# A change to a kernel

A Trainium2 kernel in raw Bass. Each change is traced through the code before it is run; then its result is given, and at the end why.

## The inputs

From the reference program:

~~~python
kernel_name = 'mk_seq_preln_d1_jaxref_r8_61decb'
_drawn_inputs = setup_inputs
def setup_inputs(seed: int=0):
    np.random.seed(seed)
    _w = jnp.asarray
    def _L0_attn_setup():
        import jax, jax.numpy as jnp
        import numpy as np
        import math
        NH, NKV, D = (32, 8, 128)
        def _alibi_slopes(n):
            cp2 = 2 ** math.floor(math.log2(n))
            base = 2.0 ** (-8.0 / cp2)
            slopes = base ** np.arange(1, cp2 + 1, dtype=np.float32)
            if cp2 != n:
                extra_base = 2.0 ** (-4.0 / cp2)
                extra = extra_base ** np.arange(1, 1 + 2 * (n - cp2), 2, dtype=np.float32)
                slopes = np.concatenate([slopes, extra])
            return slopes.astype(np.float32)
        key = jax.random.key(seed)
        k1, k2, k3 = jax.random.split(key, 3)
        B, S, H = (4, 128, 512)
        qkv_out = NH * D + 2 * NKV * D
        return {'hidden_states': jax.random.normal(k1, (B, S, H), jnp.float32) * 0.02, 'w_qkv': jax.random.normal(k2, (H, qkv_out), jnp.float32) * 0.02, 'w_o': jax.random.normal(k3, (NH * D, H), jnp.float32) * 0.02}
    _L0_attn_in = _L0_attn_setup()
    def _L0_ffn_setup():
        import jax, jax.numpy as jnp
        import numpy as np
        IN_F = 512
        OUT_F = 512
        N_CLUSTERS = 64
        THRESHOLD = 0.01
        TEMPERATURE = 0.1
        BATCH, SEQ = (4, 256)
        key = jax.random.key(seed)
        k1, k2, k3, k4, k5 = jax.random.split(key, 5)
        s = 1.0 / np.sqrt(IN_F)
        return {'input': jax.random.normal(k1, (BATCH, SEQ, IN_F), dtype=jnp.float32), 'weight': jax.random.normal(k2, (OUT_F, IN_F), dtype=jnp.float32) * s, 'bias': jax.random.uniform(k3, (OUT_F,), dtype=jnp.float32, minval=-s, maxval=s), 'centroids': jax.random.normal(k4, (N_CLUSTERS, IN_F), dtype=jnp.float32) * s, 'assignments': jax.random.randint(k5, (OUT_F,), 0, N_CLUSTERS, dtype=jnp.int32)}
    _L0_ffn_in = _L0_ffn_setup()
    _d = {'L0_attn_hidden_states': _L0_attn_in['hidden_states'], 'L0_attn_w_qkv': _L0_attn_in['w_qkv'], 'L0_attn_w_o': _L0_attn_in['w_o'], 'L0_ffn_weight': _L0_ffn_in['weight'], 'L0_ffn_bias': _L0_ffn_in['bias'], 'L0_ffn_centroids': _L0_ffn_in['centroids'], 'L0_ffn_assignments': _L0_ffn_in['assignments']}
    _x0 = _d['L0_attn_hidden_states']
    _d['L0_attn_hidden_states'] = jax.random.normal(jax.random.fold_in(jax.random.key(seed), 1), (8, 256, 512), dtype=_x0.dtype)
    del _x0
    return _d
def setup_inputs(seed=0):
    import zlib
    import numpy as np
    out = dict(_drawn_inputs(seed))
    spreads = {}
    factors = {'L0_ffn_bias': 3.354}
    for name, (base, spread) in spreads.items():
        noise = np.random.default_rng([zlib.crc32(name.encode()), seed]).standard_normal(out[name].shape)
        drawn = base * np.exp(spread * noise) if base else spread * noise
        out[name] = jnp.asarray(drawn.astype(out[name].dtype))
    for name, factor in factors.items():
        out[name] = (out[name] * factor).astype(out[name].dtype)
    return out
~~~

## The kernel

This version passes the check below. Parts that the changes do not touch are left out, as marked.

~~~python
from contextlib import ExitStack
import concourse.bass as bass
from concourse import mybir
ALU = mybir.AluOpType
ACT = mybir.ActivationFunctionType
F32 = mybir.dt.float32
F32R = mybir.dt.float32r
BF16 = mybir.dt.bfloat16
I32 = mybir.dt.int32
AX_X = mybir.AxisListType.X
P = 128
BATCH, SEQ, HID = 8, 256, 512
# ... lines 13 to 16 left out
NC = HID // P
UT = 512
QUADS = TOK // UT
TPQ = UT // P
# ... lines 21 to 36 left out
QTILES = 4
# ... lines 38 to 50 left out
def build(nc, x_in, w_qkv, w_o, w_ffn, b_ffn, cents, assign, out):
    ctx = ExitStack()
    with ctx:
# ... lines 54 to 57 left out
        acc = sb("acc", [P, TILES * HID], F32)
# ... lines 59 to 106 left out
        xa_hi = sb("xa_hi", [P, NC, UT], F32R, ffn)
        xa_lo = sb("xa_lo", [P, NC, UT], F32R, ffn)
        raws = ExitStack()
        w_raw = sb("w_raw", [P, NC, HID], F32, raws)
        c_raw = sb("c_raw", [CLUSTERS, HID], F32, raws)
        raws.close()
        xb_hi = sb("xb_hi", [P, NC, UT], F32R, ffn)
        xb_lo = sb("xb_lo", [P, NC, UT], F32R, ffn)
        wT_hi = sb("wT_hi", [P, NC, HID], F32R, ffn)
        wT_lo = sb("wT_lo", [P, NC, HID], F32R, ffn)
        selected = sb("selected", [P, TILES * HID], F32, ffn)
        cT = sb("cT", [P, NC, 2, CLUSTERS], F32R, ffn)
# ... lines 119 to 133 left out
        first_loaded = [sem(f"first_loaded{c}") for c in range(NC)]
        first_o_loaded = sem("first_o_loaded")
        w_loaded = [sem(f"w_loaded{c}") for c in range(NC)]
# ... lines 137 to 161 left out
        wo_mm = sem("wo_mm")
# ... lines 163 to 191 left out
        ln_step = sem("ln_step")
# ... lines 193 to 209 left out
        added = sem("added")
# ... lines 211 to 220 left out
        LAST = UNITS - 1
# ... lines 222 to 272 left out
        def raw_chunk(g, c):
            if isinstance(g, int) and g == 0:
                at = (QUADS - 1) * TPQ * HID
                return acc[:, at:at + QKV_W] if c == NC - 1 else raw[:, (0, 2, 1)[c], :]
# ... lines 277 to 334 left out
        def _(sp):
# ... lines 336 to 346 left out
            for c in range(NC):
# ... lines 348 to 403 left out
        def _(pool):
# ... lines 405 to 476 left out
            def body(g, k, prepare=False):
# ... lines 478 to 523 left out
                if new_group:
                    pool.wait_ge(wo_mm, u * QTILES + QTILES)
# ... lines 526 to 594 left out
        def _(act):
            act.sem_inc(pT_hi_done, CHUNKS)
            act.sem_inc(oT_hi_done, QTILES)
            act.sem_inc(cl_exp_done, 1)
            def ln_root(L):
                act.wait_ge(var_ready, L + 1)
                act.activation(rs[:, 1, :], rs[:, 0, :], ACT.Sqrt).then_inc(std_ready, 1)
# ... lines 602 to 681 left out
            def v_hi_part(u):
                act.wait_ge(v_in, u * 16 + 16)
                act.wait_ge(pv_mm, u * CHUNKS + CHUNKS)
                act.activation(v_hi[:].rearrange("p t (a e) -> p a t e", a=P // BLK),
                               vT[:].rearrange("p (a t e) -> p a t e", a=P // BLK, t=TPQ), ACT.Copy).then_inc(v_hi_done, 1)
            def ln_hi(L, j):
                act.wait_ge(ln_mm, L * TPQ + j + 1)
                act.activation(ffn_x(L - QUADS)[0][:, :, j * P:(j + 1) * P],
                               ps[:, ln_bank(L, j), :].rearrange("p (c t) -> p c t", c=NC), ACT.Copy).then_inc(ln_hi_done, 1)
            def w_ffn_hi(t):
                act.wait_ge(wT_mm, t + 1)
                if t < NC:
                    act.activation(wT_hi[:, :, t * P:(t + 1) * P], ps[:, WT_BANKS[t], :].rearrange("p (c t) -> p c t", c=NC),
                                   ACT.Copy).then_inc(wT_hi_done, 1)
                else:
                    act.activation(cT[:, :, 0, :], ps[:, WT_BANKS[NC], 0:NC * CLUSTERS].rearrange("p (c n) -> p c n", c=NC),
                                   ACT.Copy).then_inc(wT_hi_done, 1)
            def copy_logits(p):
                act.wait_ge(v_lo_done, UNITS)
                act.wait_ge(logitT_mm, p + 1)
                act.activation(logitT[:], ps[:, LOGIT_BANK, :], ACT.Copy).then_inc(logitT_copied, 1)
            def cluster_exps(p):
                act.wait_ge(cl_max_done, p + 1)
                for j in range(TPQ):
                    at = slice(j * CLUSTERS, (j + 1) * CLUSTERS)
                    ins = act.activation(cl_exp[:, at], ps[:, LOGIT_BANK, at], ACT.Exp,
                                         bias=cl_bias[:, j:j + 1], scale=INV_TEMP, accum_out=cl_sum[:, j:j + 1])
                ins.then_inc(cl_exp_done, 1)
            def scaled_bias(p):
                act.wait_ge(hits_done, p + 1)
                for j in range(TPQ):
                    act.activation(selected[:, rows(p, j, 1)], bias_bc[:], ACT.Copy,
                                   scale=selects(p)[:, j:j + 1]).then_inc(late_scaled, 1)
            def body(g, k, prepare=False):
                u = g * QUADS + k
                attn = not is_first(u)
                front = isinstance(u, int) and u < QUADS - 1
                last = isinstance(u, int) and u == LAST
                late = not isinstance(u, int) or u >= QUADS - 1
                def back(part):
                    if late and not last:
                        load_x(u, (k + 1) % QUADS, part)
                def prep(*steps):
                    for n in steps if prepare else ():
                        w_hi_part(g + 1, 0, n)
                keep(u, True)
                keep(u, False)
                if attn:
                    pT_hi_part(u, 0)
                    exps(u - 1, SCORE_BANKS - 2)
                    exps(u - 1, SCORE_BANKS - 1)
                    pT_hi_part(u, 1)
                    normalise(u - 1, 3)
                back(0)
                k_hi(u, 1, FIRST, 1)
                q_hi(u, 2, FIRST, 0, 1)
                prep(0, 1)
                if attn:
                    oT_hi_part(u, 0)
                    pT_hi_part(u, 2)
                back(1)
                if front:
                    ln_root(u + 1)
                prep(2, 3)
                if attn:
                    pT_hi_part(u, 3)
                q_hi(u, 9, FIRST, 1, 0)
                if last:
                    ln_root(4)
                k_hi(u, 11, SECOND, 0)
                q_hi(u, 12, SECOND, 0, 0)
                if attn:
                    oT_hi_part(u, 1)
                    pT_hi_part(u, 4)
                q_hi(u, 14, KEPT, 1, 1)
                back(2)
                if attn:
                    pT_hi_part(u, 5)
                    oT_hi_part(u, 2)
                prep(4, 5, 6)
                exps(u, 0)
                if attn:
                    oT_hi_part(u, 3)
                if front:
                    x_hi_parts(u + 1)
                exps(u, 1)
                if prepare:
                    w_hi_part(g + 1, 1, 0)
                if front:
                    t_hi_parts(u + 1)
                exps(u, 2)
                normalise(u, 0)
                if last:
                    for t in range(NC):
# ... lines 776 to 795 stand in the diff
            w_hi_part(0, 0, 0)
            w_hi_part(0, 1, 0)
            w_hi_part(0, 0, 1)
            w_hi_part(0, 1, 1)
            x_hi_parts(0)
            for n in (2, 3):
                for c in range(2):
                    w_hi_part(0, c, n)
            t_hi_parts(0, 0, 2)
            for n in (4, 5, 6):
                for c in range(2):
                    w_hi_part(0, c, n)
            t_hi_parts(0, 2, 4)
            for k in range(QUADS):
                body(0, k, k == QUADS - 1)
            with act.Fori(1, NKV - 1) as g:
                for k in range(QUADS):
                    body(g, k, k == QUADS - 1)
# ... lines 814 to 848 stand in the diff
        @block.vector
        def _(dve):
            steps = [0]
            def step(ins):
                steps[0] += 1
                ins.then_inc(dve_step, 1)
                dve.wait_ge(dve_step, steps[0])
            dve.sem_inc(oT_lo_done, QTILES)
            dve.sem_inc(added, QTILES)
            def ln_stats_of(L, quad, j):
                ins = dve.bn_stats(stats[:, j, :], acc[:, rows(quad, j, 1)])
                if j == ln_order(L)[-1]:
                    ins.then_inc(ln_step, 1)
            def ln_var(L):
                dve.wait_ge(ln_step, L * LN_STEPS + 1)
                dve.sem_inc(dve_marks, 1)
                for j in range(TPQ):
                    ins = dve.bn_aggr(meanvar[:, j, :], stats[:, j, :])
                ins.then_inc(ln_step, 1)
                dve.wait_ge(ln_step, L * LN_STEPS + 2)
                dve.tensor_scalar(rs[:, 0, :], meanvar[:, :, 1], LN_EPS, None, ALU.add).then_inc(var_ready, 1)
            def ln_scale(L):
                n = [2]
                def chained(ins):
                    n[0] += 1
                    ins.then_inc(ln_step, 1)
                    dve.wait_ge(ln_step, L * LN_STEPS + n[0])
                dve.wait_ge(std_ready, L + 1)
                chained(dve.reciprocal(rs[:, 2, :], rs[:, 1, :]))
                chained(dve.tensor_tensor(rs[:, 3, :], rs[:, 2, :], rs[:, 0, :], ALU.mult))
                chained(dve.scalar_tensor_tensor(rs[:, 4, :], rs[:, 3, :], -0.5, rs[:, 2, :], ALU.mult, ALU.mult))
                chained(dve.scalar_tensor_tensor(rs[:, 5, :], rs[:, 4, :], 1.5, rs[:, 2, :], ALU.add, ALU.mult))
                assert n[0] == LN_STEPS
            def ln_apply(L, j, quad):
                if L == 1:
                    dve.wait_ge(w_lo_done, W_PARTS)
                elif 1 < L < QUADS:
                    dve.wait_ge(ln_mm, L * TPQ)
                elif L >= QUADS:
                    dve.wait_ge(step_mm, STEP_PARTS * UNITS)
                dve.tensor_scalar(ln_tile(L, j), acc[:, rows(quad, j, 1)], meanvar[:, j, 0:1], rs[:, 5, j:j + 1],
                                  ALU.subtract, ALU.mult).then_inc(ln_ready, 1)
            def ln_lo(L, j):
                hi, lo = ffn_x(L - QUADS)
                at = slice(j * P, (j + 1) * P)
                dve.wait_ge(ln_hi_done, (L - QUADS) * TPQ + j + 1)
                dve.tensor_tensor(lo[:, :, at], ps[:, ln_bank(L, j), :].rearrange("p (c t) -> p c t", c=NC),
                                  hi[:, :, at].bitcast(F32), ALU.subtract).then_inc(ln_lo_done, 1)
            def x_lo_b1(L, h):
                dve.wait_ge(x_hi_done, X_HIS * L + h + 1)
                part = xr[:, 0:2, :, :, h * P:(h + 1) * P]
                dve.tensor_tensor(part[:, :, 1, :, :], ps[:, ln_bank(L, 2 + h), :].rearrange("p (s c t) -> p s c t", s=2, c=2),
                                  part[:, :, 0, :, :].bitcast(F32), ALU.subtract).then_inc(x_lo_done, 1)
            def x_lo_b2(L):
                dve.wait_ge(x_hi_done, X_HIS * L + 4)
                dve.tensor_tensor(by_half(xr[:, 5, 1, :, :]), halves(x_blocks(L, False), 1),
                                  by_half(xr[:, 5, 0, :, :]).bitcast(F32), ALU.subtract).then_inc(x_lo_done, 1)
            def x_sums(L, t):
                first, second = x_blocks(L, False), x_blocks(L, True)
                if t == T1:
                    dve.wait_ge(x_hi_done, X_HIS * L + 4)
                if t == T2:
                    dve.wait_ge(t_sum, 4 * L + 1)
                if t == T4:
                    dve.wait_ge(t_sum, 4 * L + 2)
                    if L > 0:
                        dve.wait_ge(t_lo_done, 4 * L - 4 + 2)
                in0, in1 = {T1: (by_half(x_sum(L, B12)), halves(second, 0)),
                            T2: (halves(first, 1), by_half(x_sum(L, T1))),
                            T3: (halves(first, 1), by_half(x_sum(L, B12))),
                            T4: (halves(second, 1), by_half(x_sum(L, T2)))}[t]
                dve.tensor_tensor(by_half(x_sum(L, t)), in0, in1, ALU.subtract).then_inc(t_sum, 1)
            def t_lo(i):
                t = X_ORDER[i]
                dve.wait_ge(x_hi_done, 4 + i + 1)
                dve.tensor_tensor(xr[:, X_SLOT[t], 1, :, :], x_sum(0, t), xr[:, X_SLOT[t], 0, :, :].bitcast(F32),
# ... lines 925 to 982 left out
            def turn(v, c):
                b, qt, kt, blocks = chunk_blocks(c)
                dve.wait_ge(probs_ready, v * PAIRS + 2 * b + qt + 1)
                if c == CHUNKS - 1:
                    dve.wait_ge(pv_mm, v * CHUNKS + CHUNKS + 1)
                elif c == 0:
                    dve.wait_ge(pv_mm, v * CHUNKS + CHUNKS)
                else:
                    dve.wait_ge(pv_mm, v * CHUNKS + c + 1)
                if qt == 0:
                    source = prob[:, 0, :].rearrange("p (h k) -> p h k", h=HPG)
                else:
                    source = prob[:, 1:3, :].rearrange("p t (e k) -> p (t e) k", e=2)[:, :, kt * P:(kt + 1) * P]
                dve.transpose(whole_slot(c).rearrange("p (j h c) -> p h j c", h=HPG, c=BLK),
                              source.rearrange("p h (j c) -> p h j c", c=BLK)).then_inc(p_turned, 1)
            def oT_lo_part(u, k):
                dve.wait_ge(oT_hi_done, u * QTILES + k + 1)
                dve.tensor_tensor(oT_view(oT_lo, k), pv_view(k), oT_view(oT_hi, k).bitcast(F32),
                                  ALU.subtract).then_inc(oT_lo_done, 1)
            def add_out(u, quad, k):
                dve.wait_ge(wo_mm, u * QTILES + k + 1)
                at = rows(quad, k, 1)
                dve.tensor_tensor(acc[:, at], ps[:, out_bank(u, k), :], acc[:, at], ALU.add).then_inc(added, 1)
# ... lines 1006 to 1025 left out
            def invert_sums(u, pair):
                dve.wait_ge(exp_done, u * SCORE_BANKS + 2 * pair + 2)
                at = slice(pair * HPG, (pair + 1) * HPG)
                dve.reciprocal(rinv[:, at], rowsum[:, at]).then_inc(rinv_done, 1)
            def w_ffn_lo(t):
                dve.wait_ge(wT_hi_done, t + 1)
                if t < NC:
                    dve.tensor_tensor(wT_lo[:, :, t * P:(t + 1) * P], ps[:, WT_BANKS[t], :].rearrange("p (c t) -> p c t", c=NC),
                                      wT_hi[:, :, t * P:(t + 1) * P].bitcast(F32), ALU.subtract).then_inc(wT_lo_done, 1)
                else:
                    dve.tensor_tensor(cT[:, :, 1, :], ps[:, WT_BANKS[NC], 0:NC * CLUSTERS].rearrange("p (c n) -> p c n", c=NC),
                                      cT[:, :, 0, :].bitcast(F32), ALU.subtract).then_inc(wT_lo_done, 1)
# ... lines 1038 to 1059 left out
            def dense_part(p, j):
                n = p * TPQ + j
                at = rows(p, j, 1)
                dve.wait_ge(dense_mm, n + 1)
                dve.wait_ge(bias_added, n + 1)
                dve.scalar_tensor_tensor(selected[:, at], ps[:, dense_bank(n), :], selects(p)[:, j:j + 1], selected[:, at],
                                         ALU.mult, ALU.add).then_inc(dense_out, 1)
            def body(g, k, prepare=False):
                u = g * QUADS + k
                quad = (k + QUADS - 1) % QUADS
                attn = not is_first(u)
                front = isinstance(u, int) and u < QUADS - 1
                last = isinstance(u, int) and u == LAST
                if attn:
                    turn(u - 1, 3)
                combine(u, 1, True)
                combine(u, 1, False)
                if attn:
                    invert_sums(u - 1, 3)
                combine(u, 2, True)
                combine(u, 2, False)
                if attn:
                    turn(u - 1, 4)
                    turn(u - 1, 5)
                combine(u, 3, True)
                combine(u, 3, False)
                if prepare:
                    w_partials(g + 1, 0)
                if attn:
                    oT_lo_part(u, 0)
                if front:
                    if k == 0:
                        set_up()
                    dve.wait_ge(x_loaded[u + 1], 16)
                    for j in ln_order(u + 1):
                        ln_stats_of(u + 1, u + 1, j)
                    ln_var(u + 1)
                if last:
                    for j in range(TPQ):
                        ln_stats_of(4, 0, j)
                    ln_var(4)
                combine(u, 4, True)
                combine(u, 4, False)
                turn_v(u, 0)
                if front:
                    ln_scale(u + 1)
                if last:
                    ln_scale(4)
                combine(u, 5, True)
                combine(u, 5, False)
                if attn:
                    oT_lo_part(u, 1)
                if front:
                    for j in ln_order(u + 1):
                        ln_apply(u + 1, j, u + 1)
                combine(u, 6, True)
                combine(u, 6, False)
                turn_v(u, 1)
                if attn:
                    oT_lo_part(u, 2)
                    add_out(u, quad, 0)
                add_bias(u, g, 0)
                add_bias(u, g, 1)
                if attn:
                    oT_lo_part(u, 3)
                    add_out(u, quad, 1)
                if front:
                    for h in range(2):
                        x_lo_b1(u + 1, h)
                    x_lo_b2(u + 1)
                    x_sums(u + 1, T1)
                    x_sums(u + 1, T2)
                    x_sums(u + 1, T3)
                if last:
                    for j in range(TPQ):
                        ln_apply(4, j, 0)
                add_bias(u, g, 2)
                add_bias(u, g, 3)
                invert_sums(u, 0)
                if front:
                    x_sums(u + 1, T4)
                if last:
                    for t in range(NC):
                        w_ffn_lo(t)
                if attn:
                    add_out(u, quad, 2)
                turn(u, 0)
# ... lines 1147 to 1163 stand in the diff
                add_bias(u, g, 7)
            def set_up():
                dve.wait_ge(ffn_consts, 3)
                dve.wait_ge(assign_loaded, 16)
                assigned = acc[0:CLUSTERS, rows(QUADS - 1, TPQ - 1, 1)]
                step(dve.tensor_copy(assigned, assigned.bitcast(I32)))
                dve.tensor_scalar(onehot[:], assigned, cluster_id[:], None, ALU.is_equal).then_inc(onehot_ready, 1)
                dve.wait_ge(dist_sqrt, 1)
                step(dve.reciprocal(bias[:, 1, :], bias[:, 0, :]))
                step(dve.tensor_tensor(bias[:, 2, :], bias[:, 1, :], dist[:], ALU.mult))
                step(dve.tensor_tensor(bias[:, 3, :], bias[:, 2, :], bias[:, 0, :], ALU.add))
                dve.tensor_scalar(dist[:], bias[:, 3, :], -0.5 / SCALE, None, ALU.mult).then_inc(dist_ready, 1)
            for j in ln_order(0):
                dve.wait_ge(tile_loaded[j], 16)
                ln_stats_of(0, 0, j)
            ln_var(0)
            ln_scale(0)
            for j in ln_order(0):
                ln_apply(0, j, 0)
            w_partials(0, 0)
            w_partials(0, 1)
            for h in range(2):
                x_lo_b1(0, h)
            x_sums(0, T1)
            x_sums(0, T2)
            x_sums(0, T3)
            x_lo_b2(0)
            x_sums(0, T4)
            for i in range(4):
                t_lo(i)
            for k in range(QUADS):
                body(0, k, k == QUADS - 1)
            with dve.Fori(1, NKV - 1) as g:
                for k in range(QUADS):
                    body(g, k, k == QUADS - 1)
            for k in range(QUADS):
                body(NKV - 1, k)
            u = UNITS
            def finish(t, n):
                at = slice(t * HID, (t + n) * HID)
                mask = ps[:, MASK_BANK, :].bitcast(I32).rearrange("p (a n) -> p a n", a=1).broadcast_to([P, n, HID])
                dve.wait_ge(dense_out, t + n)
                dve.copy_predicated(acc[:, at].rearrange("p (t n) -> p t n", t=n), mask,
                                    selected[:, at].rearrange("p (t n) -> p t n", t=n)).then_inc(final, n)
            def ln_begin(L, quad):
                for j in range(TPQ):
                    ln_stats_of(L, quad, j)
                ln_var(L)
            def ln_rest(L, quad):
# ... lines 1213 to 1256 stand in the diff
            cluster_hits(3)
            dve.tensor_reduce(any_hit[:], quad_hits[:].rearrange("p (q c) -> p c q", c=CLUSTERS), AX_X,
                              ALU.max).then_inc(any_ready, 1)
            dense_part(2, 2)
            dve.wait_ge(sel_mm, 1)
            dve.tensor_scalar(cluster_sel[:], ps[0:CLUSTERS, PV[0], 0:P], 0.0, None, ALU.is_gt).then_inc(csel_ready, 1)
            dense_part(2, 3)
            dve.wait_ge(sel_mm, 2)
            finish(0, 4)
            dense_part(3, 0)
            finish(4, 4)
            dense_part(3, 1)
            finish(8, 4)
            dense_part(3, 2)
            finish(12, 2)
            finish(14, 1)
            dense_part(3, 3)
            finish(15, 1)
        @block.tensor
        def _(pe):
            def three_pass(dst, terms, start, stop):
                n = 3 * len(terms)
                m = 0
                for (l_hi, l_lo), (r_hi, r_lo) in terms:
                    for l, r in ((l_hi, r_hi), (l_hi, r_lo), (l_lo, r_hi)):
                        ins = pe.matmul(dst, l, r, start=start and m == 0, stop=stop and m == n - 1)
                        m += 1
                return ins
            pe.sem_inc(pv_mm, CHUNKS)
            pe.sem_inc(wo_mm, QTILES)
            pe.wait_ge(ident_ready, 1)
            def keep_busy(n):
                for _ in range(n):
                    pe.transpose(ps[:, PJ[0], 0:P], ident[:], ident[:])
            keep_busy(36)
            def ln_transpose(L, s):
                j = ln_order(L)[s]
                pe.wait_ge(ln_ready, L * TPQ + s + 1)
                for c in range(NC):
                    ins = pe.transpose(ps[:, ln_bank(L, j), c * P:(c + 1) * P], ln_tile(L, j)[:, c * P:(c + 1) * P], ident[:])
                ins.then_inc(ln_mm, 1)
            def wait_operands(g, u, n):
                pe.wait_ge(w_lo_done, w_lo_count(g, n))
                if is_first(u):
                    pe.wait_ge(x_lo_done, (2, 2, 4, 5, 6, 6, 7)[n])
                elif isinstance(u, int) and u < QUADS:
                    if n in (2, 3, 4, 6):
                        pe.wait_ge(t_lo_done, 4 * (u - 1) + {2: 1, 3: 2, 4: 3, 6: 4}[n])
                    else:
                        pe.wait_ge(x_lo_done, 7 + 3 * (u - 1) + 3)
                        pe.wait_ge(t_sum, 4 * u + 3)
                elif n in (0, 2, 4):
                    pe.wait_ge(x_back[n // 2], u * 16 - 16 * (QUADS - 1))
            def wait_bank(u, n, a):
                kv = a == KV
                if n == 0:
                    if not is_first(u):
                        if u is not None and isinstance(u, int) and u == 1 and not kv:
                            pe.wait_ge(scores_biased, (6, 5)[a])
                        pe.wait_ge(added, u * QTILES - QTILES + {KV: 2, 1: 3, 0: 4}[a])
                elif n == 1:
                    if is_first(u):
                        if not kv:
                            pe.wait_ge(x_lo_done, 3)
                            pe.wait_ge(t_sum, 3)
                    elif not kv:
                        pe.wait_ge(scores_biased, u * SCORE_BANKS - 1 + a)
                elif n == 2:
                    pe.wait_ge(copied, u * 2 + (1 if kv else 2))
                else:
                    pe.wait_ge(combined, u * COMBINED + {3: (2, 1), 4: (4, 3), 5: (6, 5), 6: (10, 8)}[n][kv])
            def project_step(g, u, n):
                wait_operands(g, u, n)
                for m, a in enumerate((KV, 1, 0) if n == 0 else (KV, 0, 1)):
                    wait_bank(u, n, a)
                    terms = [((w_hi[:, n, c, a, :], w_lo[:, n, c, a, :]), (xr[:, n, 0, c, :], xr[:, n, 1, c, :]))
                             for c in range(2)]
# ... lines 1334 to 1336 left out
            def apply_v(u, c):
                b, qt, kt, _ = chunk_blocks(c)
                k = 2 * b + qt
                pe.wait_ge(pT_lo_done, u * CHUNKS + c + 1)
                if kt == 0:
                    pe.wait_ge(oT_lo_done, u * QTILES + k - 1)
                t = 2 * b + kt
                three_pass(ps[:, PV[k % 2], :], [((v_hi[:, t, :], v_lo[:, t, :]), (pT_hi[:, c % 2, :], ring_slot(c)))],
                           kt == 0, kt == qt).then_inc(pv_mm, 1)
            def project_out(u, k):
                pe.wait_ge(oT_lo_done, u * QTILES + k + 1)
                terms = [((oT_hi[:, k % 3, h * P:(h + 1) * P], oT_lo[:, k % 3, h * P:(h + 1) * P]),
                          (wo_hi[:, h, :], wo_lo[:, h, :])) for h in range(HPG)]
                three_pass(ps[:, out_bank(u, k), :], terms, True, True).then_inc(wo_mm, 1)
# ... lines 1351 to 1369 left out
            def transpose_weights(t):
                for c in range(NC):
                    if t < NC:
# ... lines 1373 to 1377 left out
            def cluster_logits(p):
                pe.wait_ge(ln_lo_done, p * TPQ + TPQ)
                pe.wait_ge(cl_exp_done, p + 1)
                for c in range(NC):
                    for n, x in enumerate(ffn_x(p)):
                        ins = pe.matmul(ps[:, LOGIT_BANK, :], cT[:, c, :, :], x[:, c, :], start=c == n == 0, stop=c == NC - 1 and n == 1)
# ... lines 1384 to 1390 left out
            def dense(p, j):
                at = slice(j * P, (j + 1) * P)
                n = p * TPQ + j
                if n >= 2:
                    pe.wait_ge(dense_out, n - 1)
                x_hi, x_lo = ffn_x(p)
                terms = [((x_hi[:, c, at], x_lo[:, c, at]), (wT_hi[:, c, :], wT_lo[:, c, :])) for c in range(NC)]
                three_pass(ps[:, dense_bank(n), :], terms, True, True).then_inc(dense_mm, 1)
            def body(g, k):
                u = g * QUADS + k
                attn = not is_first(u)
                front = isinstance(u, int) and u < QUADS - 1
                last = isinstance(u, int) and u == LAST
                for n in range(STEPS):
                    project_step(g, u, n)
                    if attn and n >= 3:
                        if n == 3:
                            pe.wait_ge(v_lo_done, u)
                            if isinstance(u, int) and u < QUADS:
                                pe.wait_ge(t_sum, 4 * u + 4)
                        apply_v(u, n - 3)
                early_scores = k == 1
                if early_scores:
                    pe.wait_ge(combined, u * COMBINED + 12)
                    pe.wait_ge(qk_lo_done, u * QK_LOS + 5)
                    scores(u, 0)
                    scores(u, 1)
                if attn:
                    pe.wait_ge(combined, u * COMBINED + 11)
                    pe.wait_ge(wo_ready, g + (1 if k else 0))
                    project_out(u, 0)
                    apply_v(u, CHUNKS - 2)
                if not early_scores:
                    pe.wait_ge(combined, u * COMBINED + 12)
                    pe.wait_ge(qk_lo_done, u * QK_LOS + 5)
                    scores(u, 0)
                    scores(u, 1)
                if attn:
                    pe.wait_ge(combined, u * COMBINED + 13)
                    project_out(u, 1)
                    apply_v(u, CHUNKS - 1)
                pe.wait_ge(combined, u * COMBINED + 14)
                scores(u, 2)
                scores(u, 3)
                if front:
                    if attn:
                        pe.wait_ge(oT_lo_done, u * QTILES + QTILES)
                        pe.wait_ge(added, u * QTILES + 2)
                    for s in range(TPQ):
                        ln_transpose(u + 1, s)
                if last:
                    pe.wait_ge(wc_loaded, 32)
                    pe.wait_ge(oT_lo_done, u * QTILES + QTILES)
                    pe.wait_ge(added, u * QTILES + 2)
                    for t in range(NC):
                        transpose_weights(t)
                if attn:
                    project_out(u, 2)
                pe.wait_ge(qk_lo_done, u * QK_LOS + 6)
                scores(u, 4)
                scores(u, 5)
                if last:
                    for j in range(TPQ):
                        pe.wait_ge(wT_lo_done, j + 1)
                        ln_transpose(QUADS, j)
                    pe.wait_ge(added, u * QTILES + 3)
                    transpose_weights(NC)
                if attn:
                    project_out(u, 3)
                scores(u, 6)
                scores(u, 7)
            for s in range(TPQ):
                ln_transpose(0, s)
            keep_busy(16)
            for k in range(QUADS):
                body(0, k)
            with pe.Fori(1, NKV - 1) as g:
                for k in range(QUADS):
                    body(g, k)
# ... lines 1470 to 1518 stand in the diff
            transpose_logits(3)
            dense(2, 3)
            dense(3, 0)
            pe.wait_ge(any_ready, 1)
            pe.matmul(ps[0:CLUSTERS, PV[0], 0:P], any_hit[:], ones[:], start=True, stop=True).then_inc(sel_mm, 1)
            dense(3, 1)
            pe.wait_ge(csel_ready, 1)
            pe.wait_ge(onehot_ready, 1)
            pe.wait_ge(added, u * QTILES + QTILES)
            pe.matmul(ps[:, MASK_BANK, :], cluster_sel[:], onehot[:], start=True, stop=True).then_inc(sel_mm, 1)
            dense(3, 2)
            dense(3, 3)
_INS = ['L0_attn_hidden_states', 'L0_attn_w_qkv', 'L0_attn_w_o', 'L0_ffn_weight', 'L0_ffn_bias', 'L0_ffn_centroids',
        'L0_ffn_assignments']
def kernel(**inputs):
    import numpy as np
    import concourse.bacc as bacc
    from concourse.bass_utils import run_bass_kernel_spmd
    nc = bacc.Bacc("TRN2", target_bir_lowering=False, num_devices=1)
    arrays, args = {}, []
    for name in _INS:
        a = np.ascontiguousarray(inputs[name])
        if name == 'L0_attn_hidden_states':
            a = a.reshape(TOK, HID)
        arrays[f"in_{name}"] = a
        args.append(nc.dram_tensor(f"in_{name}", a.shape, mybir.dt.from_np(a.dtype), kind="ExternalInput").ap())
    args.append(nc.dram_tensor("out", [TOK, HID], F32, kind="ExternalOutput").ap())
    build(nc, *args)
    r = run_bass_kernel_spmd(nc, [arrays], core_ids=[0])
    return r.results[0]["out"].reshape(BATCH, SEQ, HID)
~~~

## The check

Each version is built for the chip and then run in the instruction-level simulator with its race detector on. The run must end, and the outputs must be finite and agree with the reference within bounds. A version can fail by a data race, a semaphore race, a deadlock, NaN or inf, wrong values, a read of memory that it has not written, or a refusal by the build. The simulator fills memory that was never written with NaN and refuses most reads of bytes that still belong to an earlier tile. The race detector takes semaphore waits and drains, with what follows from them, as order. Queue order serves between TensorE's matmuls and transposes, except in the row-tile case below; on another engine it does not order a compute instruction's write after an earlier compute instruction's read, whatever the distance. It also counts as data races, when nothing orders them, two engines on one PSUM bank and 32-partition quadrant, reads included; two matmuls from different row tiles of one tiling mode into one bank and quadrant; and two Pool instructions in which different Q7 cores both read or both write the same 16 partitions, the cores being counted from each operand's start partition. A wait on an engine's compute instruction covers its earlier compute instructions. Most reads of SBUF or PSUM bytes last written under another tensor's name are refused, padding included.

## Change 1, to the kernel above

~~~diff
--- before.py
+++ after.py
@@ -776,20 +776,24 @@
                         w_ffn_hi(t)
                 exps(u, 3)
                 normalise(u, 1)
-                v_hi_part(u)
+                if last:
+                    for j in range(TPQ):
+                        ln_hi(4, j)
+                else:
+                    v_hi_part(u)
                 if prepare:
                     w_hi_part(g + 1, 1, 1)
                     w_hi_part(g + 1, 1, 6)
                 exps(u, 4)
                 exps(u, 5)
+                if last:
+                    w_ffn_hi(NC)
                 normalise(u, 2)
                 if prepare:
                     for n in range(2, STEPS - 1):
                         w_hi_part(g + 1, 1, n)
                 if last:
-                    for j in range(TPQ):
-                        ln_hi(4, j)
-                    w_ffn_hi(NC)
+                    v_hi_part(u)
             act.wait_ge(dist_sq, 1)
             act.activation(bias[:, 0, :], dist[:], ACT.Sqrt).then_inc(dist_sqrt, 1)
             ln_root(0)
@@ -814,35 +818,38 @@
             for k in range(QUADS):
                 body(NKV - 1, k)
             u = UNITS
+            def ln_hi_pair(L, half):
+                ln_hi(L, 2 * half)
+                ln_hi(L, 2 * half + 1)
             pT_hi_part(u, 0)
             exps(u - 1, 6)
             exps(u - 1, 7)
+            copy_logits(0)
             normalise(u - 1, 3)
             pT_hi_part(u, 1)
-            copy_logits(0)
+            cluster_exps(0)
             ln_root(5)
-            cluster_exps(0)
-            for j in range(TPQ):
-                ln_hi(5, j)
+            ln_hi_pair(5, 0)
             oT_hi_part(u, 0)
             pT_hi_part(u, 2)
+            ln_hi_pair(5, 1)
             pT_hi_part(u, 3)
             oT_hi_part(u, 1)
+            ln_root(6)
             copy_logits(1)
             pT_hi_part(u, 4)
             oT_hi_part(u, 2)
-            ln_root(6)
             cluster_exps(1)
             pT_hi_part(u, 5)
-            for j in range(TPQ):
-                ln_hi(6, j)
+            ln_hi_pair(6, 0)
+            ln_hi_pair(6, 1)
             oT_hi_part(u, 3)
             copy_logits(2)
             cluster_exps(2)
             scaled_bias(2)
             ln_root(7)
-            for j in range(TPQ):
-                ln_hi(7, j)
+            ln_hi_pair(7, 0)
+            ln_hi_pair(7, 1)
             copy_logits(3)
             cluster_exps(3)
             scaled_bias(3)
@@ -1147,17 +1154,16 @@
                 add_bias(u, g, 4)
                 invert_sums(u, 1)
                 add_bias(u, g, 5)
+                if last:
+                    for j in range(TPQ):
+                        ln_lo(4, j)
                 if attn:
                     add_out(u, quad, 3)
+                if last:
+                    w_ffn_lo(NC)
                 turn(u, 1)
                 turn(u, 2)
-                if last:
-                    invert_sums(u, 2)
-                    for j in range(TPQ):
-                        ln_lo(4, j)
-                    w_ffn_lo(NC)
-                if not last:
-                    invert_sums(u, 2)
+                invert_sums(u, 2)
                 if prepare:
                     w_partials(g + 1, 1)
                 add_bias(u, g, 6)
@@ -1213,44 +1219,52 @@
                 ln_scale(L)
                 for j in range(TPQ):
                     ln_apply(L, j, quad)
-            def ln_lows(L):
-                for j in range(TPQ):
-                    ln_lo(L, j)
+            def ln_low_pair(L, half):
+                ln_lo(L, 2 * half)
+                ln_lo(L, 2 * half + 1)
             turn(u - 1, 3)
+            ln_begin(5, 1)
             invert_sums(u - 1, 3)
-            ln_begin(5, 1)
             turn(u - 1, 4)
-            turn(u - 1, 5)
             cluster_bias(0)
             ln_rest(5, 1)
             cluster_hits(0)
-            ln_lows(5)
+            turn(u - 1, 5)
+            ln_low_pair(5, 0)
             dense_part(0, 0)
-            dense_part(0, 1)
+            ln_low_pair(5, 1)
             oT_lo_part(u, 0)
             ln_begin(6, 2)
+            dense_part(0, 1)
             oT_lo_part(u, 1)
             dense_part(0, 2)
+            ln_scale(6)
+            add_out(u, 3, 0)
+            for j in range(TPQ):
+                ln_apply(6, j, 2)
             cluster_bias(1)
-            ln_rest(6, 2)
-            add_out(u, 3, 0)
+            oT_lo_part(u, 2)
             dense_part(0, 3)
-            oT_lo_part(u, 2)
             cluster_hits(1)
             add_out(u, 3, 1)
-            ln_lows(6)
+            ln_low_pair(6, 0)
             dense_part(1, 0)
+            ln_low_pair(6, 1)
             oT_lo_part(u, 3)
             add_out(u, 3, 2)
             dense_part(1, 1)
             add_out(u, 3, 3)
+            for j in range(TPQ):
+                dve.wait_ge(added, u * QTILES + j + 1)
+                ln_stats_of(7, 3, j)
+            ln_var(7)
             cluster_bias(2)
-            ln_begin(7, 3)
             cluster_hits(2)
             dense_part(1, 2)
             ln_rest(7, 3)
             dense_part(1, 3)
-            ln_lows(7)
+            ln_low_pair(7, 0)
+            ln_low_pair(7, 1)
             dense_part(2, 0)
             dense_part(2, 1)
             cluster_bias(3)
@@ -1470,49 +1484,51 @@
             for k in range(QUADS):
                 body(NKV - 1, k)
             u = UNITS
-            def ln_pairs(L):
-                for j in range(TPQ):
-                    if j >= 2 and L < 2 * QUADS - 1:
+            def ln_pair(L, half):
+                for j in (2 * half, 2 * half + 1):
+                    if half and L < 2 * QUADS - 1:
                         pe.wait_ge(ln_lo_done, (L - QUADS) * TPQ + j - 1)
                     ln_transpose(L, j)
+            def output(k):
+                pe.wait_ge(added, u * QTILES + k)
+                project_out(u, k)
             pe.wait_ge(wT_lo_done, NC + 1)
             cluster_logits(0)
             dense(0, 0)
             transpose_logits(0)
-            pe.wait_ge(added, u * QTILES)
-            dense(0, 1)
             pe.wait_ge(v_lo_done, u)
             apply_v(u, 0)
             pe.wait_ge(scores_biased, u * SCORE_BANKS)
-            ln_pairs(5)
+            ln_pair(5, 0)
+            pe.wait_ge(added, u * QTILES)
+            dense(0, 1)
+            ln_pair(5, 1)
             apply_v(u, 1)
             apply_v(u, 2)
             dense(0, 2)
-            pe.wait_ge(added, u * QTILES)
             pe.wait_ge(wo_ready, NKV)
-            project_out(u, 0)
+            output(0)
             cluster_logits(1)
+            apply_v(u, 3)
             dense(0, 3)
             transpose_logits(1)
-            apply_v(u, 3)
-            pe.wait_ge(added, u * QTILES + 1)
-            project_out(u, 1)
-            ln_pairs(6)
+            output(1)
+            ln_pair(6, 0)
+            apply_v(u, 4)
             dense(1, 0)
-            apply_v(u, 4)
+            ln_pair(6, 1)
             apply_v(u, 5)
-            pe.wait_ge(added, u * QTILES + 2)
-            project_out(u, 2)
+            output(2)
             dense(1, 1)
+            output(3)
             cluster_logits(2)
-            pe.wait_ge(added, u * QTILES + 3)
-            project_out(u, 3)
             dense(1, 2)
             transpose_logits(2)
             dense(1, 3)
             dense(2, 0)
             pe.wait_ge(oT_lo_done, u * QTILES + QTILES)
-            ln_pairs(7)
+            ln_pair(7, 0)
+            ln_pair(7, 1)
             dense(2, 1)
             cluster_logits(3)
             dense(2, 2)
~~~

### Trace

1. Hunks in order.
 - ACT `body`, `last` only: `ln_hi(4, j)` moves ahead of `exps(u, 4)`, `w_ffn_hi(NC)` follows `exps(u, 5)`, and `v_hi_part(u)` goes to the end. It touches xa_hi, cT, v_hi, ln_hi_done, wT_hi_done and v_hi_done.
 - ACT tail: `copy_logits(0)` and `cluster_exps(0)` move earlier, `ln_hi` is split into pairs, and `ln_root(6)` precedes `copy_logits(1)`.
 - DVE `body`, `last`: `ln_lo(4, j)` precedes `add_out(u, quad, 3)`. `w_ffn_lo(NC)` precedes `turn(u, 1)`.
 - DVE tail: turns, LN stages, dense parts and adds are reordered. LN 7 statistics get explicit waits on `added`.
 - PE tail: LN transposes are split in halves, `dense(0, 1)` and its `added` wait come after `ln_pair(5, 0)`, `apply_v(u, 3)` precedes `dense(0, 3)`, and `output(3)` precedes `cluster_logits(2)`.

2. Last body: can ACT and DVE block each other?
 - ACT after exps 3: normalise 1, ln_hi(4,0..3), exps 4, exps 5, w_ffn_hi(4), normalise 2, v_hi.
 - DVE: add_bias 4, invert_sums 1, add_bias 5, ln_lo(4,0..3), add_out 3, w_ffn_lo(4), turn 1, turn 2, invert_sums 2.
 - PE: scores 4 and 5, ln_transpose(4,0..3), wait `added >= u*4+3`, transpose_weights(4), project_out 3, scores 6 and 7.
 - ln_hi needs only ln_mm 17..20, which PE gives after scores 4 and 5. add_out 2, earlier on DVE, makes `added` u*4+3, since the initial four plus later adds give u*4+k+1. exps 4 and 5 follow add_bias 4 and 5, which are earlier than ln_lo. w_ffn_hi(4) then frees w_ffn_lo(4), and invert_sums 2 frees normalise 2. The chain runs forward.

3. Does the earlier `wT_lo_done` 5 let PE into a bank still in use? PE's tail starts with `pe.wait_ge(wT_lo_done, NC + 1)` and then writes LOGIT_BANK and dense bank 0.
 - Formerly invert_sums(u, 2) preceded w_ffn_lo(NC), so exps 4 and 5 were complete.
 - Now w_ffn_lo waits `wT_hi_done` 5, issued by ACT after exps 4 and 5. A wait on an engine's compute instruction covers its earlier compute instructions, so the same reads are covered. add_out 3 is also earlier on DVE. What is dropped is turns 1 and 2, which read the SBUF tensor prob.

4. `v_hi_part(u)` late: it waits v_in and pv_mm u*6+6. apply_v(LAST, 5) is past by then. Its consumer is v_lo, on Pool by elimination because the DVE body has none. `copy_logits(0)` waits `v_lo_done` UNITS, and PE waits it before apply_v(u, 0). ACT issues v_hi before both. Pool's order and the allocations that xa and cT share with attention buffers are left out, so nothing printed shows vT under cT or xa.

5. Tail, opening.
 - PE: cluster_logits(0) needs ln_lo_done 4 and cl_exp_done 1, both met. transpose_logits(0) follows copy_logits(0), which ACT reaches after exps 6 and 7.
 - DVE turn 4 is b=1, qt=1, so it waits probs_ready v*4+4, which is normalise 3, needing invert_sums(u-1, 3). That precedes turn 4 on DVE, and normalise 3 follows copy_logits(0), which needs nothing from turn 4.
 - cluster_bias(0) frees cluster_exps(0). ln_root(5) then meets var_ready 6 from ln_begin(5), issued earlier. ln_rest(5) continues and so does cluster_hits(0). turn 5 waits pv_mm v*6+7, which is apply_v(u, 0), reached after transpose_logits(0).

6. LN 5 split. PE: ln_pair(5,0), dense(0,1), then ln_pair(5,1) waiting ln_lo_done 5 and 6.
 - DVE gives those two before dense_part(0,0). ACT does ln_hi(5,0..1), oT_hi 0 (apply_v 0 done), pT_hi 2, then ln_hi(5,2..3). ln_lo(5,2..3) is met.
 - Was the moved `added` wait protecting the banks of ln_pair(5,0)? `scores_biased >= u*8` stands before it. add_bias 7 is issued on DVE after add_out 3, so that wait covers the add too.

7. Middle of the tail.
 - PE apply_v 1 and 2, then dense(0,2) needs dense_out 1, already issued. output(0) needs `added` u*4 and oT_lo u*4+1.
 - cluster_logits(1) needs ln_lo_done 8 and cl_exp_done 2, both earlier. apply_v 3 is k=2 and waits oT_lo u*4+1. dense(0,3) needs dense_out 2, given by dense_part(0,1).
 - ACT pT_hi 3 and oT_hi 1 follow apply_v 1 and 2. ln_root(6) needs ln_begin(6), before dense_part(0,1). copy_logits(1) then serves transpose_logits(1), so cluster_bias(1) proceeds.
 - add_out 0 gives u*4+1 for output(1). ln_apply(6) precedes ln_pair(6,0).

8. End of the tail.
 - ln_pair(6,1) waits ln_lo_done 9 and 10, given before dense_part(1,0). dense(1,0) waits dense_out 3, from dense_part(0,2). oT_hi 3 needs apply_v 5, after ln_pair(6,1).
 - output(2) needs u*4+2, from add_out 1; output(3) needs u*4+3. dense(1,1) needs dense_out 4, from dense_part(0,3), which is earlier.
 - cluster_logits(2) needs ln_lo_done 12 and cl_exp_done 3. scaled_bias(2) waits hits_done 3, then ln_root(7). dense(2,0) waits dense_out 7, from dense_part(1,2), which precedes ln_rest(7). No cycle appears.

9. Buffer reuse.
 - ln_hi(6) writes xa; its ln_mm is issued after dense(0,3) on PE, and the Trainium skill's TensorE page has matmuls finish in program order. ln_hi(7) writes xb after dense(1,3).
 - ln_tile for 6 is written after ln_lo(5,3), hence after transposes of 5. In PSUM, ln_pair(6,0) follows ln_lo_done 8 and ln_pair(7) follows 12.
 - LOGIT_BANK is rewritten after cl_exp_done, and cluster_hits precedes the ln_lo that cluster_logits also waits on.

10. DVE on itself. The Trainium skill's VectorE page warns that a same-engine read after write needs a semaphore.
 - LN 7 reads acc quad 3 just after add_out 3, with `dve.wait_ge(added, u * QTILES + j + 1)` closing j=3 at u*4+4, add_out 3's own count.
 - Quad 2's adds are covered by the ln_step waits of LN 5.
 - stats reuse: ln_var(L) waits ln_step after bn_aggr before the next statistics. meanvar reuse: ln_var(6) waits the ln_step of statistics issued after ln_apply(5). rs is held by var_ready and std_ready.
 - dense_out stays in n order.

11. No fault is found in the printed lines. The riskiest access is cluster_logits(0) into LOGIT_BANK on the earlier `wT_lo_done`, closed by `dve.wait_ge(wT_hi_done, t + 1)` behind exps 5. The remainder of the risk is the unseen Pool order and the memory under xa and cT relative to the late v_hi. The forecast is a pass.

Verdict before the run: it passes the check (chance of passing: 79 in 100).

### Result

The version passed the check.

## Why change 1 passed

A near version failed with a data race:

~~~text
RaceCondition: Single-core race (core 0)
READ(acc) without proper synchronization with prior op WRITE(acc) which is DVE instruction #2502, but this READ is only synchronized with DVE instructions through #2500.
Prior Instruction I-5225 : DVE TensorTensor wait:S[wo_mm]>=132 out=[dt.float32@acc_set+7680:[[8192, 128], [1, 512]]] in=[dt.float32@ps_set+512:[[4096, 128], [1, 512]], dt.float32@acc_set+7680:[[8192, 128], [1, 512]]] op=AluOpType.add  update:S[added]++1
Current Instruction I-5229 : DVE BNStats out=[dt.float32@stats_set+18:[[24, 128], [1, 6]]] in=[dt.float32@acc_set+7680:[[8192, 128], [1, 512]]]  update:S[ln_step]++1
~~~

From that version to this one:

~~~diff
--- before.py
+++ after.py
@@ -1255,5 +1255,8 @@
             dense_part(1, 1)
             add_out(u, 3, 3)
-            ln_begin(7, 3)
+            for j in range(TPQ):
+                dve.wait_ge(added, u * QTILES + j + 1)
+                ln_stats_of(7, 3, j)
+            ln_var(7)
             cluster_bias(2)
             cluster_hits(2)
~~~

The tightest place is DVE's LN 7 statistics. They read acc quad 3 right after `add_out(u, 3, 3)`, and `cluster_bias(2)` no longer stands between as it did in the kernel before (its lines are left out, so what covered the read there is not printed).

The near version called `ln_begin(7, 3)` there. Its message names I-5225, the add waiting wo_mm 132 (u=32, k=3), and I-5229, the BNStats with stats offset 18 = 3*6. Both use acc offset 7680 = 15*512, so j=3.

"Only synchronized ... through #2500" likely means `add_out(u, 3, 2)`: `output(3)` makes PE wait for `added` u*4+3, and the last add waits on PE's wo_mm. Only the last add, #2502, was uncovered.

`dve.wait_ge(added, u * QTILES + j + 1)` reaches 132 at j=3, which is the last add's own increment.

The rule is the check's (waits and drains give order, not DVE issue order), and the message applies it. The Trainium skill's VectorE page likewise says the DRAIN does not make a same-engine read-after-write safe, though it also measured one intervening DVE op removing the stale read. Three BNStats stand between here, so stale data on a chip is unclear; not run.

The trace in hindsight. The forecast was right. Step 10 decided it: it quotes the wait and closes j=3 at u*4+4, which is 132, the count the near version lacked. Step 3's list of what is dropped is short: besides turns 1 and 2, `invert_sums(u, 2)` on DVE and, on ACT, normalise 2 and `v_hi_part(u)` no longer come before the last `wT_lo_done`. Step 11 named `cluster_logits(0)` as the riskiest access, whereas the near run failed at the LN 7 statistics. Step 4 placed v_lo on Pool by elimination, and it, step 9 (which of xa and xb each quad uses, `cluster_hits`) and step 11 (Pool order, memory under xa and cT) rested partly on left-out lines. The pass settles those doubts for the simulator only.

To carry over. When DVE instructions are reordered so that a read of an SBUF tile comes close behind the DVE write of it, check that between the two DVE has a semaphore wait that reaches that last write's own increment or a later DVE compute instruction's, or a drain. Waits that cover only the write before it leave the last tile open.
